# A change to a kernel

A Trainium2 kernel in raw Bass. Each change is traced through the code before it is run; then its result is given, and at the end why.

## The inputs

The reference program's inputs, by name, type and shape:

~~~text
x: float32 [2, 1024, 256]
ctx_1024: float32 [2, 64, 256]
mask_BxS2_bf1: bool [2, 64]
mask_SxS2_bk1: bool [1024, 64]
mask_BxSxS2_ik1: int32 [2, 1024, 64]
g_xattn: float32 [4]
g_ffn: float32 [4]
L0_xattn_Wq: float32 [256, 256]
L0_xattn_bq: float32 [256]
L0_xattn_Wk: float32 [256, 256]
L0_xattn_bk: float32 [256]
L0_xattn_Wv: float32 [256, 256]
L0_xattn_bv: float32 [256]
L0_xattn_Wo: float32 [256, 256]
L0_xattn_bo: float32 [256]
L0_xattn_gamma: float32 [256]
L0_xattn_beta: float32 [256]
L0_ffn_Wr: float32 [256, 8]
L0_ffn_br: float32 [8]
L0_ffn_W1: float32 [8, 256, 1024]
L0_ffn_b1: float32 [8, 1024]
L0_ffn_W2: float32 [8, 1024, 256]
L0_ffn_b2: float32 [8, 256]
L1_xattn_Wq: float32 [256, 256]
L1_xattn_bq: float32 [256]
L1_xattn_Wk: float32 [256, 256]
L1_xattn_bk: float32 [256]
L1_xattn_Wv: float32 [256, 256]
L1_xattn_bv: float32 [256]
L1_xattn_Wo: float32 [256, 256]
L1_xattn_bo: float32 [256]
L1_ffn_Wg: float32 [8, 256, 1024]
L1_ffn_Wu: float32 [8, 256, 1024]
L1_ffn_Wd: float32 [8, 1024, 256]
L2_xattn_Wq: float32 [256, 256]
L2_xattn_Wk: float32 [256, 256]
L2_xattn_Wv: float32 [256, 256]
L2_xattn_wq_h: float32 [256, 16]
L2_xattn_bq_h: float32 [16]
L2_xattn_wk_h: float32 [256, 16]
L2_xattn_bk_h: float32 [16]
L2_xattn_wv_h: float32 [256, 16]
L2_xattn_bv_h: float32 [16]
L2_xattn_Wo: float32 [256, 256]
L2_ffn_router_w: float32 [8, 256]
L2_ffn_w1: float32 [8, 256, 1024]
L2_ffn_b1: float32 [8, 1024]
L2_ffn_w2: float32 [8, 1024, 256]
L2_ffn_b2: float32 [8, 256]
L3_xattn_wq_kernel: float32 [256, 256]
L3_xattn_wq_bias: float32 [256]
L3_xattn_wk_kernel: float32 [256, 256]
L3_xattn_wk_bias: float32 [256]
L3_xattn_wv_kernel: float32 [256, 256]
L3_xattn_wv_bias: float32 [256]
L3_xattn_wo_kernel: float32 [256, 256]
L3_xattn_wo_bias: float32 [256]
L3_ffn_gate_w: float32 [256, 8]
L3_ffn_gate_b: float32 [8]
L3_ffn_w1: float32 [8, 256, 1024]
L3_ffn_b1: float32 [8, 1024]
L3_ffn_w2: float32 [8, 1024, 256]
L3_ffn_b2: float32 [8, 256]
~~~

## The kernel

This version passes the check below. Parts that the changes do not touch are left out, as marked.

~~~python
from contextlib import ExitStack
import numpy as np
import concourse.bass as bass
from concourse import mybir
ALU = mybir.AluOpType
ACT = mybir.ActivationFunctionType
AX = mybir.AxisListType
F32 = mybir.dt.float32
F32R = mybir.dt.float32r
BF16 = mybir.dt.bfloat16
U8 = mybir.dt.uint8
I32 = mybir.dt.int32
U32 = mybir.dt.uint32
P = 128
B, SEQ, D = 2, 1024, 256
S2 = 64
T = B * SEQ
NT = T // P
TB = NT // B
KD = D // P
GROUP = 4
GT = GROUP * P
NG = NT // GROUP
H, HD = 16, 16
HC = P // HD
PAIRS = H // 2
VC = 2 * HD + 2
E = 8
F = 1024
FC = F // P
LN_EPS = 1e-5
BIG = 3.0e38
MASKED = {1: -10000.0, 2: -1.0e9, 3: -1.0e9}
HALF = F // 2
FH = HALF // P
UNITS = 2 * E
SLOTS = 3 * P
CAP = {0: 256, 2: 384, 3: 320}
ITEMS = {0: T // 256 + E - 1, 2: E, 3: E}
IR = {0: 256, 2: 384, 3: 384}
TOPK = {0: 1, 2: 1, 3: 2}
LOW_ON_VECTOR = {0: True, 2: True, 3: True}
LAG = 3
MAX_TILES = 32
FAR = float(1 << 20)
PIECE = 1024
def build(nc, a, out, subs):
    with ExitStack() as ctx:
        def sb(name, shape, dt=F32, stack=ctx):
            return stack.enter_context(nc.sbuf_tensor(name, shape, dt))
        def sem(name):
            return ctx.enter_context(nc.semaphore(name))
        xs = sb("xs", [P, NT, D])
        lnx = sb("lnx", [P, NT, D])
        xT = sb("xT", [P, KD, T])
        ident = sb("ident", [P, P])
        ones = sb("ones", [P, 1])
# ... lines 58 to 72 left out
        ps = ctx.enter_context(nc.psum_tensor("ps", [P, 8, 512], F32))
# ... lines 74 to 99 left out
        x_tok = nc.dram_tensor("x_tok", (T, D), F32, kind="Internal").ap()
        y_tok = {l: nc.dram_tensor(f"y_tok{l}", (TOPK[l] * T, D), F32, kind="Internal").ap() for l in TOPK}
# ... lines 102 to 109 left out
            def asb(name, shape, dt=F32):
                return sb(name, shape, dt, attn_mem)
# ... lines 112 to 114 left out
            bmask = asb("bmask", [P, NT, S2])
            mask8 = asb("mask8", [P, TB, S2], U8)
            mask32 = asb("mask32", [P, NT, S2], I32)
            sc = asb("sc", [P, 2, H, S2])
            smax = asb("smax", [P, 2, H])
            pt = asb("pt", [P, PAIRS, P])
# ... lines 121 to 124 left out
            kblk = sb("kblk", [P, B, KD, HC, S2], stack=mha_mem)
            vblk = sb("vblk", [P, B, PAIRS, VC], stack=mha_mem)
            kt = sb("kt", [P, KD, P], stack=mha_mem)
            qt = sb("qt", [P, 2, KD, P], stack=mha_mem)
# ... lines 129 to 142 left out
            def asb(name, shape, dt=F32):
                return sb(name, shape, dt, a0_mem)
# ... lines 145 to 178 left out
        m_kv, m_kt, m_kblk, m_q, m_qt, m_s, m_min, m_max, m_sub, m_exp = (
            sem(f"m_{n}") for n in ("kv", "kt", "kblk", "q", "qt", "s", "min", "max", "sub", "exp"))
        m_ptr, m_pta, m_ptd, m_av, m_rs, m_oh, m_otr, m_ot, m_proj, m_bo = (
            sem(f"m_{n}") for n in ("ptr", "pta", "ptd", "av", "rs", "oh", "otr", "ot", "proj", "bo"))
# ... lines 183 to 193 left out
        def row(v, n):
            return v.rearrange("(o n) -> o n", o=1).to_broadcast([P, n])
        def col(v):
            return v
        block = ctx.enter_context(nc.Block())
        x_dram = a["x"].rearrange("b (t p) d -> p (b t) d", p=P)
        BIAS = {0: 96, 1: 64, 3: 64}
        bias_at = {0: 96, 1: 160, 3: 224}
        COUNTS = {f"ffn{l}": (4 * ITEMS[l], ITEMS[l], ITEMS[l] * FC, ITEMS[l]) for l in ITEMS}
        COUNTS["ffn1"] = (3 * UNITS, UNITS, UNITS * NG * FH, 0)
        PIECES, CHUNKS, EXPERTS = {}, {}, {}
# ... lines 205 to 214 left out
        MOE = [l for l in (0, 2, 3) if f"ffn{l}" in subs]
        FETCHED, MC, ROW_MOVES, HOT = {}, {}, {}, {}
# ... lines 217 to 222 left out
        PRIMED = 4
        WAT = {layer: i + 1 for i, layer in enumerate(l for l in (0, 1, 2, 3) if f"attn{l}" in subs)}
        MASKS = {layer: i + 1 for i, layer in enumerate(l for l in (1, 2, 3) if f"attn{l}" in subs)}
        N = {name: i for i, name in enumerate(subs)}
        @block.sync
        def _(sp):
# ... lines 229 to 234 left out
            def load_moe():
                for l in (0, 2, 3):
                    sp.dma_start(wr[:, l, :, :], a[f"router{l}"].rearrange("(k p) e -> p k e", p=P)).then_inc(in_moe, 16)
                    sp.dma_start(b1c[:, l, :], a[f"b1_{l}"]).then_inc(in_moe, 16)
                    sp.dma_start(b2c[:, l, :], a[f"b2_{l}"]).then_inc(in_moe, 16)
                sp.dma_start(rb[:, 0, :], row(a["L0_ffn_br"], E)).then_inc(in_moe, 16)
                sp.dma_start(rb[:, 3, :], row(a["L3_ffn_gate_b"], E)).then_inc(in_moe, 16)
                sp.wait_ge(zeroed, 1)
                for l in (2, 3):
                    for h in range(TOPK[l]):
                        sp.dma_start(y_tok[l].rearrange("(h p c) d -> h p (c d)", h=TOPK[l], p=P)[h],
                                     wraw[:, :, :].rearrange("p q c -> p (q c)")).then_inc(zeroed, 16)
            def expert_weights(layer, e, u, pieces=range(4)):
                w1, w2 = a[f"L{layer}_w1"], a[f"L{layer}_w2"]
                for q in pieces:
                    sp.wait_ge(w_lo, PIECES[f"ffn{layer}"] + 4 * u + q + 1)
                    if q < 2:
                        sp.dma_start(wraw[:, q, :], w1.rearrange("e (k p) f -> e k p f", p=P)[e, q]).then_inc(w_in[q], 16)
                    else:
                        sp.dma_start(wraw[:, q, :].rearrange("p (c d) -> p c d", c=4),
                                     w2.rearrange("e (h c p) d -> e h p c d", h=2, p=P)[e, q - 2]).then_inc(w_in[q], 16)
            def keep_tokens(layer):
                for g in range(NG):
                    sp.wait_ge(ln_done, NT * N[f"ffn{layer}"] + GROUP * (g + 1))
                    sp.dma_start(x_tok.rearrange("(t p) d -> p t d", p=P)[:, g * GROUP:(g + 1) * GROUP, :],
                                 lnx[:, g * GROUP:(g + 1) * GROUP, :]).then_inc(ln_kept, 16)
            def moe(layer):
                items, tiles = ITEMS[layer], IR[layer] // P
                def expert_of(e):
                    return sp.value_load(item_expert[0:1, bass.ds(e, 1)], min_val=0, max_val=E - 1) if layer == 0 else e
# ... lines 265 to 276 left out
            def load_wat(n):
                if n > 0:
                    before = max(l for l in range(n) if f"attn{l}" in N)
                    sp.wait_ge(x_done, NT * (N[f"attn{before}"] + 1))
                for i in range(4):
                    sp.dma_start(wat[:, i, :, :], a[f"attn{n}"][i].rearrange("(k p) e -> p k e", p=P)).then_inc(in_wat, 16)
# ... lines 283 to 287 left out
            def load_vectors(layer, n):
                sp.wait_ge(x_done, NT * n)
                for i, v in enumerate(("bv", "bo")):
                    sp.dma_start(brow[:, i, :], row(a[f"L{layer}_{v}"], D)).then_inc(in_bias, 16)
                for i, v in enumerate(("bq", "bk")):
                    sp.dma_start(bcol[:, KD * i:KD * (i + 1)], a[f"L{layer}_{v}"]).then_inc(in_bias, 16)
                if layer == 1:
                    sp.dma_start(mask8[:, 0:B, :], a["mask_BxS2_bf1"].rearrange("(o b) s -> o b s", o=1).to_broadcast([P, B, S2])).then_inc(in_mask, 16)
                else:
                    sp.dma_start(mask32[:, :, :], a["mask_BxSxS2_ik1"].rearrange("b (t p) s -> p (b t) s", p=P)).then_inc(in_mask, 16)
            def stream_ffn1():
                with sp.Fori(0, E) as e:
                    for half in range(2):
                        for q, src in enumerate((a["L1_ffn_Wg"], a["L1_ffn_Wu"], a["L1_ffn_Wd"])):
                            sp.wait_ge(w_lo, PIECES["ffn1"] + 6 * e + 3 * half + q + 2)
                            if q < 2:
                                sp.dma_start(wraw[:, q, :].rearrange("p (k f) -> p k f", k=KD),
                                             src.rearrange("e (k p) (h f) -> e h p k f", p=P, h=2)[e, half]).then_inc(w_in[q], 16)
                            else:
                                sp.dma_start(wraw[:, q, :].rearrange("p (c d) -> p c d", c=FH),
                                             src.rearrange("e (h c p) d -> e h p c d", h=2, p=P)[e, half]).then_inc(w_in[q], 16)
            def load_attn2(n):
                sp.wait_ge(x_done, NT * n)
                sp.dma_start(wh[:, :, :, :], a["attn2_heads"].rearrange("i (k p) j -> p i k j", p=P)).then_inc(in_a2, 16)
                sp.dma_start(bh[:, :], a["attn2_bias"]).then_inc(in_a2, 16)
                sp.dma_start(bvh[:, :], row(a["L2_xattn_bv_h"], HD)).then_inc(in_a2, 16)
                sp.dma_start(mask8[:, :, :], a["mask_SxS2_bk1"].rearrange("(t p) s -> p t s", p=P)).then_inc(in_mask, 16)
# ... lines 315 to 347 left out
        def _(pool):
            pool.memset(ident[:, :], 0.0).then_inc(const_done, 1)
            pool.memset(ones[:, :], 1.0).then_inc(const_done, 1)
            pool.memset(eps[:, :], LN_EPS).then_inc(const_done, 1)
# ... lines 352 to 356 left out
            pool.affine_select(out=hmask[:, :], in_=hmask[:, :], compare_op=ALU.is_ge, fill=0.0,
                               base=0, pattern=[[-HD, HC]], channel_multiplier=1).then_inc(const_done, 1)
            pool.wait_ge(const_done, 7)
            pool.affine_select(out=hmask[:, :], in_=hmask[:, :], compare_op=ALU.is_ge, fill=0.0,
                               base=HD - 1, pattern=[[HD, HC]], channel_multiplier=-1).then_inc(const_done, 1)
            pool.memset(wraw[:, :, :], 0.0).then_inc(zeroed, 1)
            pool.memset(ones_b[:, :], 1.0).then_inc(const_done, 1)
            pool.memset(tri[:, :], 1.0).then_inc(const_done, 1)
            pool.iota(desc[:, :], pattern=[[-1, E]], base=E, channel_multiplier=0, allow_small_or_imprecise_dtypes=True).then_inc(const_done, 1)
            pool.iota(first_row[:, :], pattern=[[SLOTS, E]], base=-1, channel_multiplier=0, allow_small_or_imprecise_dtypes=True).then_inc(const_done, 1)
            pool.iota(steps[:, :], pattern=[[IR[0], E]], base=0, channel_multiplier=0, allow_small_or_imprecise_dtypes=True).then_inc(const_done, 1)
            pool.iota(item_no[:, :], pattern=[[1, NT]], base=0, channel_multiplier=0, allow_small_or_imprecise_dtypes=True).then_inc(const_done, 1)
            pool.iota(lane[:, :], pattern=[[1, P]], base=0, channel_multiplier=0).then_inc(const_done, 1)
            pool.iota(tile_no[:, :], pattern=[[1, MAX_TILES]], base=0, channel_multiplier=0).then_inc(const_done, 1)
            pool.iota(token_code[:, :, :].rearrange("p c t -> p (c t)"), pattern=[[P, 2 * NT]], base=-2 * T, channel_multiplier=0, allow_small_or_imprecise_dtypes=True).then_inc(const_done, 1)
            pool.iota(own_lane[:, :], pattern=[[0, 1]], base=0, channel_multiplier=1, allow_small_or_imprecise_dtypes=True).then_inc(const_done, 1)
            pool.wait_ge(const_done, 18)
            pool.memset(steps[:, 0:1], -1.0).then_inc(const_done, 1)
# ... lines 375 to 395 left out
            def mha(layer, m, n):
                pool.wait_ge(x_done, NT * n)
                for r in range(2):
                    pool.tensor_copy(ctxD[:, :, :, r, :], ctxT[:, :, :].rearrange("p k (b s) -> p k b s", b=B)).then_inc(m_tab, 1)
                pool.memset(vblk[:, :, :, :], 0.0).then_inc(m_tab, 1)
                pool.wait_ge(m_tab, 5 * m + 3)
                for r in range(2):
                    pool.memset(vblk[r * S2:(r + 1) * S2, :, :, 2 * HD + r:2 * HD + r + 1], 1.0).then_inc(m_tab, 1)
                pool.wait_ge(m_tab, 5 * m + 5)
                pool.wait_ge(in_bias, bias_at[layer])
# ... lines 406 to 415 left out
            def split(layer, ppu):
                def unit(u, s):
                    pool.wait_ge(w_used, u + 1)
                    for q in range(ppu):
                        done = PIECES[layer] + u * ppu + q + 1
                        pool.wait_ge(w_in[q], 16 * (LOADS[layer][q] + u + 1))
                        pool.tensor_tensor(whi[:, s, q, :], wraw[:, q, :], zero[:, :].to_broadcast([P, PIECE]), ALU.add).then_inc(w_hi, 1)
                        pool.wait_ge(w_hi, done)
                        pool.tensor_tensor(wlo[:, s, q, :], wraw[:, q, :], whi[:, s, q, :].bitcast(F32), ALU.subtract).then_inc(w_lo, 1)
                with pool.Fori(0, COUNTS[layer][1], 2) as u:
                    for s in range(2):
                        unit(u + s, s)
# ... lines 428 to 430 left out
                def lower(u, q):
                    pool.wait_ge(w_hi, PIECES[name] + 4 * u + q + 1)
                    pool.tensor_tensor(wlo[:, u % 2, q, :], wraw[:, q, :], whi[:, u % 2, q, :].bitcast(F32), ALU.subtract).then_inc(w_lo, 1)
                def gather(e):
                    if e >= 2:
                        pool.wait_ge(x_tr, EXPERTS[name] + e - 1)
                    for j in range(tiles):
                        pool.indirect_dma_start(out=x_row[:, e % 2, j, :], out_offset=None, in_=x_tok,
                                                in_offset=bass.IndirectOffsetOnAxis(ap=x_idx[:, e * tiles + j:e * tiles + j + 1], axis=0),
                                                bounds_check=T - 1, oob_is_err=False).then_inc(x_in[e % 2], 16)
                def scatter(e):
                    pool.wait_ge(y_copied, EXPERTS[name] + e + 1)
                    for j in range(tiles):
                        pool.indirect_dma_start(out=y_tok[layer],
                                                out_offset=bass.IndirectOffsetOnAxis(ap=y_idx[:, e * tiles + j:e * tiles + j + 1], axis=0),
                                                in_=y_row[:, e % 2, j, :], in_offset=None,
                                                bounds_check=TOPK[layer] * T - 1, oob_is_err=False).then_inc(y_st[e % 2], 16)
# ... lines 448 to 487 left out
        def _(pe):
            def mm(out_, lhsT, rhs, start, stop):
                return pe.matmul(out_, lhsT, rhs, start=start, stop=stop)
# ... lines 491 to 518 left out
                def query(s):
                    j, b = divmod(s, B)
                    blk = slice((j + b * (NG // B)) * GT, (j + b * (NG // B) + 1) * GT)
                    for c in range(KD):
                        for k in range(KD):
                            last = mm(ps[:, c, :], wat[:, 0, k, c * P:(c + 1) * P], xT[:, k, blk], k == 0, k == KD - 1)
                    last.then_inc(a0_q, 1)
# ... lines 526 to 549 left out
                            last = mm(ps[:, 4 + t // 2, (t % 2) * D:(t % 2 + 1) * D], q_o[:, c, t * P:(t + 1) * P],
                                      wat[:, 3, c, :], c == 0, c == KD - 1)
                    last.then_inc(a0_proj, 1)
            attn0()
            def mha(layer, m, n):
                pe.wait_ge(in_wat, 64 * WAT[layer])
                pe.wait_ge(m_tab, 5 * m + 2)
                pe.wait_ge(x_done, NT * n)
                for c in range(KD):
                    for k in range(KD):
                        mm(ps[:, 4, c * P:(c + 1) * P], wat[:, 1, k, c * P:(c + 1) * P], ctxT[:, k, :], k == 0, k == KD - 1)
                for b in range(B):
                    for k in range(KD):
                        last = mm(ps[:, 5, b * D:(b + 1) * D], ctxD[:, k, b, :, :], wat[:, 2, k, :], k == 0, k == KD - 1)
                last.then_inc(m_kv, 1)
                turn_norm(n)
                pe.wait_ge(xt_done, NG * (n + 1))
                pe.wait_ge(m_kblk, 8 * (m + 1))
                pe.wait_ge(m_tab, 5 * (m + 1))
                base = NT * m
                def query(i):
                    for c in range(KD):
                        for k in range(KD):
                            last = mm(ps[:, 0, c * P:(c + 1) * P], wat[:, 0, k, c * P:(c + 1) * P], xT[:, k, bass.ts(i, P)], k == 0, k == KD - 1)
                    last.then_inc(m_q, 1)
                def scores(i, first=False):
                    pe.wait_ge(m_qt, 2 * (base + i + 1))
                    if not first:
                        pe.wait_ge(m_min, base + i)
                    for c in range(KD):
                        last = mm(ps[:, 1 + c, :], qt[:, 0, c, :], kblk[:, i // TB, c, :, :], True, True)
                    last.then_inc(m_s, 1)
                def turn_probs(i, j):
                    pe.wait_ge(m_exp, base + i + 1)
                    for q in range(PAIRS):
                        last = pe.transpose(ps[:, 3 + q // 4, (q % 4) * P:(q % 4 + 1) * P], sc[:, j, 2 * q:2 * q + 2, :], ident[:, :])
                    last.then_inc(m_ptr, 1)
                def values(i):
                    pe.wait_ge(m_pta, base + i + 1)
                    pe.wait_ge(m_ptd, base + i + 1)
                    for q in range(PAIRS):
                        last = mm(ps[:, 5, q * VC:(q + 1) * VC], pt[:, q, :], vblk[:, i // TB, q, :], True, True)
                    last.then_inc(m_av, 1)
                def turn_heads(i):
                    pe.wait_ge(m_oh, base + i + 1)
                    for c in range(KD):
                        last = pe.transpose(ps[:, 6, c * P:(c + 1) * P], oh[:, c * P:(c + 1) * P], ident[:, :])
                    last.then_inc(m_otr, 1)
                def output(i):
                    pe.wait_ge(m_ot, base + i + 1)
                    if n > 0 or not isinstance(i, int) or i > 0:
                        pe.wait_ge(x_done, NT * n + i)
                    for c in range(KD):
                        last = mm(ps[:, 7, 0:D], ot[:, c, :], wat[:, 3, c, :], c == 0, c == KD - 1)
                    last.then_inc(m_proj, 1)
                def step(i, j, first=False, ahead=True):
                    if ahead:
                        query(i + 2)
                    turn_probs(i, j)
                    if not first:
                        turn_heads(i - 1)
                    if ahead:
                        scores(i + 2)
                    if not first:
                        output(i - 1)
                    values(i)
                query(0)
                scores(0, True)
                query(1)
                scores(1)
                step(0, 0, first=True)
                with pe.Fori(1, NT - 4, 2) as i:
                    step(i, 1)
                    step(i + 1, 0)
                step(NT - 3, 1)
                step(NT - 2, 0, ahead=False)
                step(NT - 1, 1, ahead=False)
                turn_heads(NT - 1)
                output(NT - 1)
            def ffn1(n):
                shared = CHUNKS["ffn1"]
                turn_norm(n, wide=True)
                pe.wait_ge(xt_done, NG * n + 3)
                pe.wait_ge(xl_done, 3)
                def up(c, s, f, blk, start=False, left=False):
                    if not (start and f < 2):
                        pe.wait_ge(f_h, c - 1)
                    tok = bass.ts(blk, GT)
                    for q in range(2):
                        for k in range(KD):
                            w = slice(k * HALF + f * P, k * HALF + (f + 1) * P)
                            o = ps[:, (f % 2) * 2 + q, :]
                            first = mm(o, whi[:, s, q, w], xTh[:, k, tok], k == 0, False)
                            if left and q == k == 0:
                                first.then_inc(w_used, 1)
                            mm(o, whi[:, s, q, w], xTl[:, k, tok], False, False)
                            last = mm(o, wlo[:, s, q, w], xTh[:, k, tok], False, k == KD - 1)
                    last.then_inc(f_up, 1)
                def down(c, s, f):
                    pe.wait_ge(f_lo, shared + c + 1)
                    if f == 0:
                        pe.wait_ge(f_yevac, c // FH + 1)
                    for d in range(KD):
                        w = slice(f * D + d * P, f * D + (d + 1) * P)
                        o = ps[:, 4 + d, :]
                        mm(o, whi[:, s, 2, w], h_hi[:, f, :], f == 0, False)
                        mm(o, whi[:, s, 2, w], h_lo[:, f, :], False, False)
                        last = mm(o, wlo[:, s, 2, w], h_hi[:, f, :], False, f == FH - 1)
                    last.then_inc(f_used, 1)
# ... lines 659 to 698 left out
                def router(g):
                    pe.wait_ge(xt_done, NG * n + g + 1)
                    for i in range(g * GROUP, (g + 1) * GROUP):
                        for k in range(KD):
                            last = mm(ps[:, 4, i * E:(i + 1) * E], xT[:, k, i * P:(i + 1) * P], wr[:, layer, k, :], k == 0, k == KD - 1)
                    if g == NG - 1:
                        last.then_inc(r_logits, 1)
# ... lines 706 to 725 left out
                def turn_rows(e, s):
                    pe.wait_ge(x_in[s], 16 * (ROW_MOVES[layer][s] + tiles) + 8 * tiles * (e - s))
                    for k in range(KD):
                        for j in range(tiles):
                            last = pe.transpose(ps[:, 6 + k, j * P:(j + 1) * P], x_row[:, s, j, k * P:(k + 1) * P], ident[:, :])
                    last.then_inc(x_tr, 1)
# ... lines 732 to 761 left out
                def turn_back(e, s):
                    pe.wait_ge(y_out, PRIMED + EXPERTS[name] + e + 1)
                    for j in range(tiles):
                        for k in range(KD):
                            o = ps[:, 6 + j // 2, (j % 2) * D + k * P:(j % 2) * D + (k + 1) * P]
                            last = pe.transpose(o, y_t[:, k, j * P:(j + 1) * P], ident[:, :])
                    last.then_inc(y_tr, 1)
# ... lines 769 to 799 left out
            def attn2(n):
# ... lines 801 to 839 left out
                for i in range(NT + 1):
                    if i < NT:
                        if i >= 2:
                            pe.wait_ge(a2_act, 3 + NG + i - 1)
                        pe.transpose(ps[:, 2 + i % 2, 0:P], oh8[:, i, :, :], ident[:, :]).then_inc(a2_pe, 1)
                    if i > 0:
                        pe.wait_ge(a2_act, 3 + NG + i)
                        if i > 2:
                            pe.wait_ge(x_done, NT * n + i - 2)
                        mm(ps[:, 4 + (i - 1) % 2, 0:D], ot8[:, (i - 1) % 2, :], wo8[:, :], True, True).then_inc(a2_pe, 1)
            if "attn2" in N:
                attn2(N["attn2"])
# ... lines 852 to 858 left out
        def _(act):
            act.wait_ge(in_gate, 32)
            act.activation(gates[:, :], gates_raw[:, :], ACT.Tanh).then_inc(gates_done, 1)
            act.wait_ge(ctx_tr, 1)
            act.activation(ctxT[:, :, :], ps[:, 7, 0:D].rearrange("p (k s) -> p k s", k=KD), ACT.Copy).then_inc(ctxT_done, 1)
            def std(n):
                act.wait_ge(var_done, n + 1)
                act.activation(st_std[:, :], st_var[:, :], ACT.Sqrt, bias=eps[:, :]).then_inc(std_done, 1)
            def copy_turned(n, dst, wide=False):
                for g in range(NG):
                    act.wait_ge(tr_done, NG * n + g + 1)
                    act.activation(dst[:, :, g * GT:(g + 1) * GT], ps[:, (g if wide else g % 2) * 2:(g if wide else g % 2) * 2 + 2, :],
                                   ACT.Copy).then_inc(xt_done, 1)
            act.wait_ge(const_done, 8)
            std(0)
            copy_turned(0, xT)
            act.wait_ge(a0_kmin, 1)
            act.activation(k0_min[:, :], k0_min[:, :], ACT.Exp).then_inc(a0_kexp, 1)
            with act.Fori(0, NG // B) as j:
                for b in range(B):
                    s = j * B + b
                    act.wait_ge(a0_q, s + 1)
                    act.wait_ge(a0_num, s + 1)
                    for c in range(KD):
                        act.wait_ge(a0_qmin, 2 * s + c + 1)
                        act.activation(q_relu[:, c, :], ps[:, c, :], ACT.Relu, bias=bcol0[:, c:c + 1]).then_inc(a0_qexp, 1)
                    act.activation(q_min[:, :, :], q_min[:, :, :], ACT.Exp).then_inc(a0_qexp, 1)
            std(1)
            def mha(layer, m, n):
                std(n + 1)
                act.wait_ge(m_kv, m + 1)
                act.wait_ge(in_bias, bias_at[layer])
                for c in range(KD):
                    act.activation(kt[:, c, :], ps[:, 4, c * P:(c + 1) * P], ACT.Identity, bias=bcol[:, KD + c:KD + c + 1]).then_inc(m_kt, 1)
                copy_turned(n, xT)
                base = NT * m
                def query(i):
                    act.wait_ge(m_q, base + i + 1)
                    for c in range(KD):
                        act.activation(qt[:, 0, c, :], ps[:, 0, c * P:(c + 1) * P], ACT.Identity, bias=bcol[:, c:c + 1]).then_inc(m_qt, 1)
                def exps(i, j):
                    act.wait_ge(m_sub, base + i + 1)
                    act.activation(sc[:, j, :, :], sc[:, j, :, :], ACT.Exp).then_inc(m_exp, 1)
                def probs(i):
                    act.wait_ge(m_ptr, base + i + 1)
                    act.activation(pt[:, 0:4, :], ps[:, 3, :].rearrange("p (q t) -> p q t", q=4), ACT.Copy).then_inc(m_pta, 1)
                def heads(i):
                    act.wait_ge(m_otr, base + i + 1)
                    act.activation(ot[:, :, :], ps[:, 6, 0:D].rearrange("p (c t) -> p c t", c=KD), ACT.Copy).then_inc(m_ot, 1)
                def step(i, j, first=False, queries=True, more=True):
                    if queries:
                        query(i + 2)
                    probs(i)
                    if not first:
                        heads(i - 1)
                    if more:
                        exps(i + 1, 1 - j)
                query(0)
                query(1)
                exps(0, 0)
                step(0, 0, first=True)
                with act.Fori(1, NT - 4, 2) as i:
                    step(i, 1)
                    step(i + 1, 0)
                step(NT - 3, 1)
                step(NT - 2, 0, queries=False)
                step(NT - 1, 1, queries=False, more=False)
                heads(NT - 1)
            def ffn1(n):
                shared = CHUNKS["ffn1"]
                std(n + 1)
                copy_turned(n, xTh, wide=True)
                def silu(c, f):
                    act.wait_ge(f_up, shared + c + 1)
                    act.activation(h_act[:, f % 2, :], ps[:, (f % 2) * 2, :], ACT.Silu).then_inc(f_act, 1)
                def upper(c, f):
                    act.wait_ge(f_h, c + 1)
                    act.wait_ge(f_used, shared + c - FH + 2)
                    act.activation(h_hi[:, f, :], h_32[:, f % 2, :], ACT.Copy).then_inc(f_hi, 1)
                for f in range(FH):
                    silu(f, f)
                    if f > 0:
                        act.wait_ge(f_h, f)
                        act.activation(h_hi[:, f - 1, :], h_32[:, (f - 1) % 2, :], ACT.Copy).then_inc(f_hi, 1)
                with act.Fori(1, UNITS * NG) as blk:
                    for f in range(FH):
# ... lines 945 to 947 left out
            def moe(layer, n):
# ... lines 949 to 951 left out
                def weights_upper(u, s, q):
                    act.wait_ge(w_in[q], 16 * (LOADS[name][q] + u + 1))
                    act.activation(whi[:, s, q, :], wraw[:, q, :], ACT.Copy).then_inc(w_hi, 1)
                for q in range(4):
                    weights_upper(0, 0, q)
# ... lines 957 to 960 left out
                def rows_upper(e, s):
                    act.wait_ge(x_tr, EXPERTS[name] + e + 1)
                    act.activation(xTh[:, :, s * GT * 2:s * GT * 2 + cap], ps[:, 6:8, 0:cap], ACT.Copy).then_inc(x_hi, 1)
                def hidden(e, f, ex, start=False):
                    c = CHUNKS[name] + e * FC + f
                    act.wait_ge(f_up, c + 1)
                    act.activation(ps[:, f % 2, 0:cap], ps[:, f % 2, 0:cap], func, bias=b1c[:, layer, bass.ds(ex * FC + f, 1)]).then_inc(m_act, 1)
                    act.wait_ge(m_act, MC[name] + e * FC + f + 1)
                    if not (start and f < 3):
                        act.wait_ge(f_used, c - FH + 2)
                    act.activation(h_hi[:, f % 4, 0:cap], ps[:, f % 2, 0:cap], ACT.Copy).then_inc(f_hi, 1)
                def expert(e, s, start=False, end=False):
                    ex = act.value_load(item_expert[0:1, bass.ds(e, 1)], min_val=0, max_val=E - 1) if layer == 0 else e
                    for f in range(FC):
                        hidden(e, f, ex, start)
                        if f % 2 == 0 and not end:
                            if f == 4 and not start:
                                act.wait_ge(f_used, CHUNKS[name] + e * FC + 1)
                            weights_upper(e + 1, 1 - s, f // 2)
                        if f == 1 and not end:
                            rows_upper(e + 1, 1 - s)
# ... lines 982 to 997 left out
            def attn2(n):
                std(n + 1)
                copy_turned(n, xT)
                act.wait_ge(a2_pe, 1)
                act.activation(wqkv[:, :, :, :], ps[:, 4, 0:3 * KD * HD].rearrange("p (i k j) -> p i k j", i=3, k=KD), ACT.Copy).then_inc(a2_act, 1)
                for g in range(NG):
                    act.wait_ge(a2_pe, 3 + g)
                    act.activation(qhT[:, g * GT:(g + 1) * GT], ps[0:HD, g, :], ACT.Identity, bias=bh[:, 0:1]).then_inc(a2_act, 1)
                act.wait_ge(a2_dve, 9)
                act.activation(sc[:, 0, :, :], sc[:, 0, :, :], ACT.Exp).then_inc(a2_act, 1)
                act.wait_ge(a2_pe, 8)
                act.activation(pt[:, 0:4, :], ps[:, 6, :].rearrange("p (q t) -> p q t", q=4), ACT.Copy).then_inc(a2_act, 1)
                for i in range(NT):
                    act.wait_ge(a2_pe, 9 + (2 * i if i else 1))
                    act.activation(ot8[:, i % 2, :], ps[:, 2 + i % 2, 0:P], ACT.Copy).then_inc(a2_act, 1)
            if "attn2" in N:
                attn2(N["attn2"])
# ... lines 1015 to 1021 left out
        def _(dve):
            links = [0]
            def link(ins):
                links[0] += 1
                ins.then_inc(link_s, 1)
                dve.wait_ge(link_s, links[0])
# ... lines 1028 to 1040 left out
            def norm(n):
                stats(n + (n > 0))
                for i in range(NT):
                    dve.tensor_scalar(lnx[:, i, :], xs[:, i, :], st_mean[:, i:i + 1], st_rstd[:, i:i + 1],
                                      ALU.subtract, ALU.mult).then_inc(ln_done, 1)
            def next_stats(n, i):
                if n + 1 < len(subs):
                    dve.wait_ge(x_done, NT * n + i + 1)
                    dve.bn_stats(bn[:, i, :], xs[:, i, :]).then_inc(bn_done, 1)
# ... lines 1050 to 1056 left out
            link(dve.tensor_tensor(k0[:, :], ps[:, 4, 0:D], brow0[:, 0, :], ALU.add))
            dve.tensor_scalar(k0_min[:, :], k0[:, :], 0.0, None, ALU.min).then_inc(a0_kmin, 1)
            dve.tensor_tensor(v0[:, :], ps[:, 5, 0:D], brow0[:, 1, :], ALU.add).then_inc(a0_k, 1)
            dve.wait_ge(a0_kexp, 1)
# ... lines 1061 to 1066 left out
            def tiles_of(s):
                j, b = divmod(s, B)
                return range((j + b * (NG // B)) * GROUP, (j + b * (NG // B) + 1) * GROUP)
            def residual(s):
                dve.wait_ge(a0_proj, s + 1)
                for t, tile in enumerate(tiles_of(s)):
                    dve.tensor_tensor(lnx[:, tile, :], lnx[:, tile, :], ps[:, 4 + t // 2, (t % 2) * D:(t % 2 + 1) * D],
                                      ALU.add).then_inc(a0_res, 2 if t == GROUP - 1 else 1)
            def sums(s):
                dve.wait_ge(a0_res, 8 * (s + 1))
                for tile in tiles_of(s):
                    dve.bn_stats(bn[:, tile, :], lnx[:, tile, :]).then_inc(bn_done, 1)
            for s in range(NG):
                dve.wait_ge(a0_q, s + 1)
                for c in range(KD):
                    dve.tensor_scalar(q_min[:, c, :], ps[:, c, :], bcol0[:, c:c + 1], 0.0, ALU.add, ALU.min).then_inc(a0_qmin, 1)
                dve.wait_ge(a0_qexp, 3 * s + 3)
                dve.tensor_tensor(q_relu[:, :, :], q_relu[:, :, :], q_min[:, :, :], ALU.add).then_inc(a0_den, 1)
# ... lines 1085 to 1107 left out
                    next_stats(0, i - 1)
            next_stats(0, NT - 1)
            def mha(layer, m, n):
                norm(n)
                dve.wait_ge(m_kt, KD * (m + 1))
                for b in range(B):
                    for c in range(KD):
                        dve.tensor_tensor(kblk[:, b, c, :, :], kt[:, c, b * S2:(b + 1) * S2].unsqueeze(1).to_broadcast([P, HC, S2]),
                                          hmask[:, :].unsqueeze(2).to_broadcast([P, HC, S2]), ALU.mult).then_inc(m_kblk, 1)
                dve.wait_ge(m_kv, m + 1)
                dve.wait_ge(m_tab, 5 * m + 3)
                dve.wait_ge(in_bias, bias_at[layer])
                for b in range(B):
                    for r in range(2):
                        h = slice(r * S2, (r + 1) * S2)
                        dve.tensor_tensor(vblk[h, b, :, r * HD:(r + 1) * HD],
                                          ps[h, 5, b * D:(b + 1) * D].rearrange("p (q r d) -> p q r d", r=2, d=HD)[:, :, r, :],
                                          brow[h, 0, :].rearrange("p (q r d) -> p q r d", r=2, d=HD)[:, :, r, :],
                                          ALU.add).then_inc(m_kblk, 1)
                dve.wait_ge(in_mask, 16 * MASKS[layer])
                if layer == 1:
                    nb = B
                    src = mask8[:, 0:B, :]
                else:
                    nb = NT
                    src = mask32[:, :, :]
                link(dve.tensor_scalar(bmask[:, 0:nb, :], src, 0.0, BIG, ALU.not_equal, ALU.mult))
                link(dve.tensor_scalar(bmask[:, 0:nb, :], bmask[:, 0:nb, :], MASKED[layer], None, ALU.add))
                base = NT * m
                def bound(i, j):
                    dve.wait_ge(m_s, base + i + 1)
                    row_ = i // TB if layer == 1 else i
                    dve.tensor_tensor(sc[:, j, :, :], ps[:, 1:3, :].rearrange("p c (h s) -> p (c h) s", h=HC),
                                      bmask[:, bass.ds(row_, 1), :].to_broadcast([P, H, S2]), ALU.min).then_inc(m_min, 1)
                def maxima(i, j):
                    dve.wait_ge(m_min, base + i + 1)
                    dve.tensor_reduce(smax[:, j, :], sc[:, j, :, :], AX.X, ALU.max).then_inc(m_max, 1)
                def probs(i):
                    dve.wait_ge(m_ptr, base + i + 1)
                    dve.tensor_copy(pt[:, 4:8, :], ps[:, 4, :].rearrange("p (q t) -> p q t", q=4)).then_inc(m_ptd, 1)
                def heads(i):
                    av = ps[:, 5, 0:PAIRS * VC].rearrange("p (q v) -> p q v", q=PAIRS)
                    dve.wait_ge(m_av, base + i + 1)
                    dve.reciprocal(rsum[:, :, :], av[:, :, 2 * HD:VC]).then_inc(m_rs, 1)
                    dve.wait_ge(m_rs, base + i + 1)
                    dve.tensor_tensor(oh[:, :].rearrange("p (q r d) -> p q r d", r=2, d=HD),
                                      av[:, :, 0:2 * HD].rearrange("p q (r d) -> p q r d", r=2),
                                      rsum[:, :, :].unsqueeze(3).to_broadcast([P, PAIRS, 2, HD]), ALU.mult).then_inc(m_oh, 1)
                def residual(i):
                    dve.wait_ge(m_proj, base + i + 1)
                    dve.scalar_tensor_tensor(out=xs[:, i, :], in0=ps[:, 7, 0:D], scalar=gates[:, layer:layer + 1], in1=xs[:, i, :],
                                             op0=ALU.mult, op1=ALU.add).then_inc(x_done, 1)
                def step(i, j, first=False, ahead=True):
                    probs(i)
                    if ahead:
                        bound(i + 2, j)
                    if not first:
                        residual(i - 1)
                    heads(i)
                    if not first:
                        next_stats(n, i - 1)
                    if ahead:
                        maxima(i + 2, j)
                for j in range(2):
                    bound(j, j)
                    maxima(j, j)
                dve.wait_ge(m_bo, (NT + 1) * (m + 1))
                step(0, 0, first=True)
                with dve.Fori(1, NT - 4, 2) as i:
                    step(i, 1)
# ... lines 1178 to 1191 left out
                def product(c, f, start=False):
                    dve.wait_ge(f_act, c + 1)
                    if not start:
                        dve.wait_ge(f_hi, shared + c - 1)
                        dve.wait_ge(f_lo, shared + c - 1)
                    dve.tensor_tensor(h_32[:, f % 2, :], h_act[:, f % 2, :], ps[:, (f % 2) * 2 + 1, :], ALU.mult).then_inc(f_h, 1)
                def lower(c, f):
                    dve.wait_ge(f_hi, shared + c + 1)
                    dve.tensor_tensor(h_lo[:, f, :], h_32[:, f % 2, :], h_hi[:, f, :].bitcast(F32), ALU.subtract).then_inc(f_lo, 1)
                def add_up(blk, first=False):
                    dve.wait_ge(f_used, shared + blk * FH + FH + 1)
                    dve.wait_ge(f_yevac, blk + 1)
                    tok = bass.ts(blk % NG, GT)
                    if first:
                        dve.tensor_copy(xT[:, :, tok], ps[:, 4:6, :]).then_inc(f_yevac, 1)
                        return
                    dve.tensor_tensor(xT[:, :, tok], xT[:, :, tok], ps[:, 4:6, :], ALU.add).then_inc(f_yevac, 1)
# ... lines 1209 to 1212 left out
                def block_steps(blk, first=False):
                    for f in range(FH):
                        product(blk * FH + f, f)
                        lower(blk * FH + f - 1, (f - 1) % FH)
                        if f == 1:
                            add_up(blk - 1, first)
# ... lines 1219 to 1231 left out
            def per_token(v, k=E):
                return v.unsqueeze(2).to_broadcast([P, NT, k])
            def per_expert(v):
                return v.unsqueeze(1).to_broadcast([P, NT, E])
            def choose(top, oh):
                link(dve.tensor_reduce(top, r_p[:, :, :], AX.X, ALU.max))
                link(dve.tensor_tensor(r_key[:, :, :], r_p[:, :, :], per_token(top), ALU.is_equal))
                link(dve.tensor_tensor(r_key[:, :, :], r_key[:, :, :], per_expert(desc[:, :]), ALU.mult))
                link(dve.tensor_reduce(r_k[:, :], r_key[:, :, :], AX.X, ALU.max))
                link(dve.tensor_tensor(oh, r_key[:, :, :], per_token(r_k[:, :]), ALU.is_equal))
            def first_rows_of_items():
                def pair(u, v, op):
                    return dve.tensor_tensor(r_grid[:, :, :], u.unsqueeze(2).to_broadcast([P, NT, E]), v.unsqueeze(1).to_broadcast([P, NT, E]), op)
                def square(u, v, op):
                    return dve.tensor_tensor(r_grid[:, 0:E, :], u.unsqueeze(2).to_broadcast([P, E, E]), v.unsqueeze(1).to_broadcast([P, E, E]), op)
# ... lines 1247 to 1253 left out
                link(dve.tensor_reduce(r_m[:, :], r_grid[:, :, :], AX.X, ALU.add))
                dve.tensor_scalar(item_expert[:, :], r_m[:, :], float(E - 1), None, ALU.min).then_inc(r_item, 1)
                link(dve.tensor_tensor(r_count[:, :], r_upto[:, :], r_items[:, :], ALU.subtract))
                link(dve.tensor_scalar(r_count[:, :], r_count[:, :], float(IR[0]), -1.0, ALU.mult, ALU.add))
                return r_count[:, :]
            def route(layer, nth):
# ... lines 1260 to 1297 left out
                def per_tile(v):
                    return v.rearrange("p c t -> p (c t)").unsqueeze(2).to_broadcast(tokens)
# ... lines 1300 to 1308 left out
                for c in range(TOPK[layer]):
                    for g in range(NG):
                        four = slice(g * GROUP, (g + 1) * GROUP)
                        dve.tensor_tensor(hot_lane[:, c, four, :], r_in[:, c, four].unsqueeze(2).to_broadcast([P, GROUP, P]),
                                          lane[:, :].unsqueeze(1).to_broadcast([P, GROUP, P]), ALU.is_equal).then_inc(r_hot, 1)
                dve.wait_ge(r_tok, nth + 1)
                link(dve.tensor_scalar(r_tokens[:, 0:used], ps[:, 7, 0:used], float(TOPK[layer] * T), None, ALU.add))
# ... lines 1316 to 1319 left out
            def moe(layer, n):
# ... lines 1321 to 1330 left out
                def rows_lower(e, s):
                    dve.wait_ge(x_hi, EXPERTS[name] + e + 1)
                    tok = slice(s * GT * 2, s * GT * 2 + cap)
                    dve.tensor_tensor(xTl[:, :, tok], ps[:, 6:8, 0:cap], xTh[:, :, tok].bitcast(F32), ALU.subtract).then_inc(x_lo, 1)
                def lower(e, f):
                    dve.wait_ge(f_hi, CHUNKS[name] + e * FC + f + 1)
                    dve.tensor_tensor(h_lo[:, f % 4, 0:cap], ps[:, f % 2, 0:cap], h_hi[:, f % 4, 0:cap].bitcast(F32), ALU.subtract).then_inc(f_lo, 1)
                def output(e, s):
                    ex = dve.value_load(item_expert[0:1, bass.ds(e, 1)], min_val=0, max_val=E - 1) if layer == 0 else e
                    dve.wait_ge(f_used, CHUNKS[name] + (e + 1) * FC + 1)
                    dve.tensor_tensor(y_t[:, :, 0:cap], ps[:, 2 + 2 * s:4 + 2 * s, 0:cap],
                                      b2c[:, layer, bass.ds(ex * KD, KD)].unsqueeze(2).to_broadcast([P, KD, cap]), ALU.add).then_inc(y_out, 1)
                def output_rows(e, s):
                    dve.wait_ge(y_tr, EXPERTS[name] + e + 1)
                    dve.wait_ge(y_st[s], 16 + 16 * ROW_MOVES[layer][s] + 8 * tiles * (e - s))
                    two = ps[:, 6, :].rearrange("p (j d) -> p j d", j=2)
                    dve.tensor_copy(y_row[:, s, 0:tiles - 1, :], two[:, 0:tiles - 1, :]).then_inc(y_half, 1)
                    dve.wait_ge(y_half, EXPERTS[name] + e + 1)
                    dve.tensor_copy(y_row[:, s, tiles - 1, :], ps[:, 7, 0:D] if tiles == 3 else two[:, 1, :]).then_inc(y_copied, 1)
                def weights_lower(u, s, q):
                    dve.wait_ge(w_hi, PIECES[name] + 4 * u + q + 1)
                    dve.tensor_tensor(wlo[:, s, q, :], wraw[:, q, :], whi[:, s, q, :].bitcast(F32), ALU.subtract).then_inc(w_lo, 1)
                def expert(e, s, start=False, end=False):
                    for f in range(FC):
                        lower(e, f)
                        if LOW_ON_VECTOR[layer] and f % 2 == 1 and not end:
                            weights_lower(e + 1, 1 - s, f // 2)
                        if f == LAG - 1 and not start:
                            output(e - 1, 1 - s)
                        if f == LAG + 2 and not start:
                            output_rows(e - 1, 1 - s)
                        if f == 1 and not end:
                            rows_lower(e + 1, 1 - s)
# ... lines 1364 to 1395 left out
            def attn2(n):
# ... lines 1397 to 1401 left out
                dve.wait_ge(a2_act, 1)
                dve.tensor_scalar(bmask[:, 0:TB, :], bmask[:, 0:TB, :], MASKED[2], None, ALU.add).then_inc(a2_dve, 1)
                dve.wait_ge(in_a2, 48)
                dve.wait_ge(a2_pool, 3)
# ... lines 1406 to 1411 left out
                for b in range(B):
                    dve.tensor_tensor(sc[:, 0, b * TB:(b + 1) * TB, :], ps[:, 4 + b, :].rearrange("p (t s) -> p t s", t=TB),
                                      bmask[:, 0:TB, :], ALU.min).then_inc(a2_dve, 1)
                dve.wait_ge(a2_dve, 7)
                dve.tensor_reduce(smax[:, 0, :], sc[:, 0, :, :], AX.X, ALU.max).then_inc(a2_dve, 1)
                dve.wait_ge(a2_dve, 8)
                dve.tensor_tensor(sc[:, 0, :, :], sc[:, 0, :, :], smax[:, 0, :].unsqueeze(2).to_broadcast([P, H, S2]), ALU.subtract).then_inc(a2_dve, 1)
                dve.wait_ge(a2_pe, 8)
                dve.tensor_copy(pt[:, 4:8, :], ps[:, 7, :].rearrange("p (q t) -> p q t", q=4)).then_inc(a2_dve, 1)
                dve.wait_ge(a2_pe, 9)
                av = ps[:, 0:2, 0:PAIRS * (HD + 1)].rearrange("p r (q v) -> p r q v", q=PAIRS)
# ... lines 1423 to 1443 left out
ATTN = {0: [f"L0_xattn_W{n}" for n in "qkvo"], 1: [f"L1_xattn_W{n}" for n in "qkvo"], 3: [f"L3_xattn_w{n}_kernel" for n in "qkvo"]}
INS = ["x", "ctx_1024", "mask_BxS2_bf1", "mask_SxS2_bk1", "mask_BxSxS2_ik1", "g_xattn", "g_ffn",
       "L0_xattn_bk", "L0_xattn_bv", "L0_xattn_bo", "L0_xattn_gamma", "L0_xattn_beta",
       "L2_xattn_bv_h", "L0_ffn_br", "L3_ffn_gate_b", "L1_ffn_Wg", "L1_ffn_Wu", "L1_ffn_Wd"]
SUBS = ["attn0", "ffn0", "attn1", "ffn1", "attn2", "ffn2", "attn3", "ffn3"]
def kernel(**inputs):
    import concourse.bacc as bacc
    from concourse.bass_utils import run_bass_kernel_spmd as run
    def arr(n):
        return np.ascontiguousarray(inputs[n])
    def cols(n):
        return np.ascontiguousarray(arr(n).reshape(-1, P).T)
# ... lines 1456 to 1475 left out
    a = {n: nc.dram_tensor(f"in_{n}", v.shape, mybir.dt.from_np(v.dtype), kind="ExternalInput").ap() for n, v in arrays.items()}
    arrays = {f"in_{n}": v for n, v in arrays.items()}
    out = nc.dram_tensor("out", (B, SEQ, D), F32, kind="ExternalOutput").ap()
# ... lines 1479 to 1482 left out
~~~

## The check

Each version is built for the chip and then run in the instruction-level simulator with its race detector on. The run must end, and the outputs must be finite and agree with the reference within bounds. A version can fail by a data race, a semaphore race, a deadlock, NaN or inf, wrong values, a read of memory that it has not written, or a refusal by the build. The simulator fills memory that was never written with NaN and refuses most reads of bytes that still belong to an earlier tile. The race detector takes semaphore waits and drains, with what follows from them, as order. Queue order serves between TensorE's matmuls and transposes, except in the row-tile case below; on another engine it does not order a compute instruction's write after an earlier compute instruction's read, whatever the distance. It also counts as data races, when nothing orders them, two engines on one PSUM bank and 32-partition quadrant, reads included; two matmuls from different row tiles of one tiling mode into one bank and quadrant; and two Pool instructions in which different Q7 cores both read or both write the same 16 partitions, the cores being counted from each operand's start partition. A wait on an engine's compute instruction covers its earlier compute instructions. Most reads of SBUF or PSUM bytes last written under another tensor's name are refused, padding included.

## Change 1, to the kernel above

~~~diff
--- before.py
+++ after.py
@@ -24,6 +24,7 @@
 H, HD = 16, 16
 HC = P // HD
 PAIRS = H // 2
+STRIPS = P // (2 * HD)
 VC = 2 * HD + 2
 E = 8
 F = 1024
@@ -577,18 +578,22 @@
                     if not first:
                         pe.wait_ge(m_min, base + i)
                     for c in range(KD):
-                        last = mm(ps[:, 1 + c, :], qt[:, 0, c, :], kblk[:, i // TB, c, :, :], True, True)
-                    last.then_inc(m_s, 1)
+                        for r in range(STRIPS):
+                            d = slice(r * 2 * HD, (r + 1) * 2 * HD)
+                            last = mm(ps[:, 1 + r, c * P:(c + 1) * P], qt[d, 0, c, :], kblk[d, i // TB, c, 2 * r:2 * r + 2, :], True, True)
+                            if c == KD - 1:
+                                last.then_inc(m_s, 1)
                 def turn_probs(i, j):
                     pe.wait_ge(m_exp, base + i + 1)
                     for q in range(PAIRS):
-                        last = pe.transpose(ps[:, 3 + q // 4, (q % 4) * P:(q % 4 + 1) * P], sc[:, j, 2 * q:2 * q + 2, :], ident[:, :])
+                        last = pe.transpose(ps[:, 1 + q // 2, (2 + q % 2) * P:(3 + q % 2) * P], sc[:, j, 2 * q:2 * q + 2, :], ident[:, :])
                     last.then_inc(m_ptr, 1)
                 def values(i):
                     pe.wait_ge(m_pta, base + i + 1)
                     pe.wait_ge(m_ptd, base + i + 1)
                     for q in range(PAIRS):
-                        last = mm(ps[:, 5, q * VC:(q + 1) * VC], pt[:, q, :], vblk[:, i // TB, q, :], True, True)
+                        heads = q % KD * STRIPS + q // KD
+                        last = mm(ps[:, 5, heads * VC:(heads + 1) * VC], pt[:, q, :], vblk[:, i // TB, heads, :], True, True)
                     last.then_inc(m_av, 1)
                 def turn_heads(i):
                     pe.wait_ge(m_oh, base + i + 1)
@@ -618,10 +623,8 @@
                 query(1)
                 scores(1)
                 step(0, 0, first=True)
-                with pe.Fori(1, NT - 4, 2) as i:
-                    step(i, 1)
-                    step(i + 1, 0)
-                step(NT - 3, 1)
+                for i in range(1, NT - 2):
+                    step(i, i % 2)
                 step(NT - 2, 0, ahead=False)
                 step(NT - 1, 1, ahead=False)
                 turn_heads(NT - 1)
@@ -901,7 +904,7 @@
                     act.activation(sc[:, j, :, :], sc[:, j, :, :], ACT.Exp).then_inc(m_exp, 1)
                 def probs(i):
                     act.wait_ge(m_ptr, base + i + 1)
-                    act.activation(pt[:, 0:4, :], ps[:, 3, :].rearrange("p (q t) -> p q t", q=4), ACT.Copy).then_inc(m_pta, 1)
+                    act.activation(pt[:, 0:4, :].rearrange("p (r q) t -> p r (q t)", r=2), ps[:, 1:3, 2 * P:4 * P], ACT.Copy).then_inc(m_pta, 1)
                 def heads(i):
                     act.wait_ge(m_otr, base + i + 1)
                     act.activation(ot[:, :, :], ps[:, 6, 0:D].rearrange("p (c t) -> p c t", c=KD), ACT.Copy).then_inc(m_ot, 1)
@@ -1135,16 +1138,17 @@
                 link(dve.tensor_scalar(bmask[:, 0:nb, :], bmask[:, 0:nb, :], MASKED[layer], None, ALU.add))
                 base = NT * m
                 def bound(i, j):
-                    dve.wait_ge(m_s, base + i + 1)
+                    dve.wait_ge(m_s, STRIPS * (base + i + 1))
                     row_ = i // TB if layer == 1 else i
-                    dve.tensor_tensor(sc[:, j, :, :], ps[:, 1:3, :].rearrange("p c (h s) -> p (c h) s", h=HC),
-                                      bmask[:, bass.ds(row_, 1), :].to_broadcast([P, H, S2]), ALU.min).then_inc(m_min, 1)
+                    dve.tensor_tensor(sc[:, j, :, :].rearrange("p (r k) s -> p r k s", r=STRIPS),
+                                      ps[:, 1:1 + STRIPS, 0:2 * P].rearrange("p r (k s) -> p r k s", s=S2),
+                                      bmask[:, bass.ds(row_, 1), :].unsqueeze(2).to_broadcast([P, STRIPS, H // STRIPS, S2]), ALU.min).then_inc(m_min, 1)
                 def maxima(i, j):
                     dve.wait_ge(m_min, base + i + 1)
                     dve.tensor_reduce(smax[:, j, :], sc[:, j, :, :], AX.X, ALU.max).then_inc(m_max, 1)
                 def probs(i):
                     dve.wait_ge(m_ptr, base + i + 1)
-                    dve.tensor_copy(pt[:, 4:8, :], ps[:, 4, :].rearrange("p (q t) -> p q t", q=4)).then_inc(m_ptd, 1)
+                    dve.tensor_copy(pt[:, 4:8, :].rearrange("p (r q) t -> p r (q t)", r=2), ps[:, 3:5, 2 * P:4 * P]).then_inc(m_ptd, 1)
                 def heads(i):
                     av = ps[:, 5, 0:PAIRS * VC].rearrange("p (q v) -> p q v", q=PAIRS)
                     dve.wait_ge(m_av, base + i + 1)
~~~

### Trace

1. Hunks in order.
- Constant `STRIPS = P // (2 * HD)` = 4.
- PE `scores`: eight 32-row matmuls into banks 1..4, columns 0:256; four `m_s` increments per tile.
- PE `turn_probs`: transposes move from banks 3, 4 to banks 1..4, columns 256:512.
- PE `values`: slot `q` of `pt` is paired with `vblk` pair `heads`; bank 5.
- PE loop: `Fori` replaced by Python `range(1, NT - 2)`.
- ACT `probs`: reads `ps[:, 1:3, 2 * P:4 * P]` into `pt[:, 0:4]`.
- DVE `bound`: waits `m_s` at four times the count, reads banks 1..4, columns 0:256, writes `sc` as (r, k).
- DVE `probs`: reads `ps[:, 3:5, 2 * P:4 * P]` into `pt[:, 4:8]`.

2. Operands of `scores`. `qt[d, 0, c, :]` is [32, 128], and `kblk[d, b, c, 2r:2r+2, :]` is [32, 2, 64]. Both start at partition 32r, giving 0, 32, 64, 96. The output is [128, 128] fp32 inside one bank. The Trainium skill, "TensorE: Matmul & The Clock Gate", allows row tile positions 0/32/64/96 taken from the operands' start partitions. Do two row tiles share a bank? Strip r writes only bank 1 + r, for both c, so they do not. `start=True` for c = 1 clears only bits, and nothing accumulates in these banks.

3. Head order. With HC = 8, partition strip r holds heads 2r and 2r+1 of chunk c, and `hmask` zeroes the other head's 16 rows. Bank 1 + r, column c·128 + hh·64 holds head 8c + 2r + hh. `bound` maps k = 2c + hh, so the `sc` slot is 4r + 2c + hh. Slot pair q = 2r + c holds global pair 4c + r. `heads = q % KD * STRIPS + q // KD` gives q=0→0, q=1→4, q=2→1, q=7→7, which equals 4c + r. The transposes put q in bank 1 + q//2 at column (2 + q%2)·128. ACT's (r q) view of banks 1, 2 returns q = 0..3, and DVE's view of banks 3, 4 returns q = 4..7. The arithmetic agrees with the old layout.

4. `m_s` counts. Four increments per tile, and `bound(i)` waits for 4·(base + i + 1): 4 for tile 0, 8 for tile 1, 64 at i = 15 for m = 0. All come from PE matmuls, which complete in program order, so each value has one meaning. The count closes.

5. Loop. The old code ran i = 1..12 in `Fori(1, 12, 2)` and then `step(13, 1)`. The new `range(1, 14)` runs 1..13 with j = i % 2. These are the same steps.

6. Old bank ownership: banks 1, 2 for scores (PE writes, DVE `bound` reads); bank 3 for ACT `probs`; bank 4 for DVE `probs`. New ownership: banks 1..4 each carry scores in the low half and transposed probabilities in the high half. The Trainium skill, "PSUM — Partial Sum Buffer", warns that two engines on one bank and quadrant collide even at disjoint columns, reads included. All these accesses span 128 partitions, so every pair across engines needs an order.

7. PE `turn_probs(0)` against DVE `bound(1)`. The PE prologue is `query(0)`, `scores(0)`, `query(1)`, `scores(1)`, then step 0: `query(2)`, `turn_probs(0, 0)`. `scores(1)` waits `m_min >= base + 1`, which covers `bound(0)` only. `turn_probs(0)` waits `m_exp >= base + 1`, the exp of tile 0, which waits `m_sub >= base + 1`. DVE order is `bound(0)`, `maxima(0)`, `bound(1)`, `maxima(1)`. The producer of `m_sub` is left out. The printed chain runs from `maxima(0)`, and no printed wait on it names `bound(1)`. `turn_probs(0)` now writes banks 1..4 while `bound(1)` reads banks 1..4. This is open on the printed lines, but it depends partly on unseen ones.

8. PE `scores(i + 2)` against ACT `probs(i)`. Step 0 on PE: `query(2)`, `turn_probs(0)`, `scores(2)`, `values(0)`. `scores(2)` waits `m_qt >= 2 * (base + 3)` and `m_min >= base + 2`.
- ACT step 0 runs `query(2)` and then `probs(0)`. The `m_qt` wait is met by `query(2)`, which precedes `probs(0)`, so it does not cover the copy.
- `m_min >= base + 2` is `bound(1)` of the DVE prologue, which comes before any `probs`.
- `m_pta` is waited on only in `values(0)`, after `scores(2)`.

ACT `probs(0)` starts on `m_ptr >= base + 1` and reads banks 1, 2. At the same point PE goes straight from the transposes to `scores(2)`, writing bank 1 (r = 0) and bank 2 (r = 1). No wait links the two in either direction. In the old code `probs` read bank 3 and the scores wrote banks 1, 2, so no wait was needed. Every wait of both instructions is printed, and the pair is unordered.

9. The same pair on DVE. DVE `probs(0)` waits only `m_ptr >= base + 1` and reads banks 3, 4. `scores(2)` writes bank 3 (r = 2) and bank 4 (r = 3), with `m_ptd` unwaited until `values(0)`. This is a second unordered pair on the first step.

10. Middle trip, i = 5. PE runs `turn_heads(4)` before `scores(7)`. It waits `m_oh >= base + 5`, which is DVE `heads(4)`, issued in step 4 before `probs(5)`. `scores(7)` waits `m_qt` for ACT `query(7)`, issued before ACT `probs(5)`, and `m_min >= base + 7`, which is `bound(6)` from step 4. Neither `probs(5)` is covered, so the conflict repeats. On the last steps, 14 and 15, `ahead=False` removes `scores` and the conflict with it.

11. ACT `probs(i)` against DVE `bound(i + 2)`, both reading banks 1, 2. `bound(2)` waits `m_s >= 4 * (base + 3)`, following `scores(2)`, which step 8 shows is not after ACT `probs(0)`. This gives a read against a read on one bank, also unordered.

12. Remaining places. `turn_probs(i + 1)` follows `values(i)` on PE, which waited `m_pta` and `m_ptd`, so the high halves are not overwritten early. Bank 4 earlier held K for ACT's `kt` copy. `scores(0)` follows `m_kblk >= 8 * (m + 1)`, whose DVE writers waited `m_kt`, so that reuse is closed. Banks 1..3 from `turn_norm` are covered by the `xt_done` wait. No SBUF tensor is added. The new DVE operands of `bound` have three free dimensions and one PSUM input.

13. Weighing. The values, the counts and the loop are consistent. The operand shapes match what the hardware allows, though a refusal of the strip at partition 96 by the builder cannot be excluded from the printed lines. The first possible fault is step 7, which depends on unseen lines. The certain faults are steps 8 and 9: `scores(2)` writes banks 1..4 with no order against the ACT and DVE `probs(0)` reads of those banks, in the first step of the first `mha` call. The forecast is a PSUM bank conflict reported as a data race.

Verdict before the run: it fails with a data race (chance of passing: 4 in 100).

### Result

The version failed with a data race.

~~~text
PsumBankConflict: PSUM bank conflict (core 0): PE WRITE(ps) and the earlier DVE READ(ps) both use PSUM bank 1, partitions 0-31, and nothing orders them: the earlier instruction is DVE instruction #535 and engine PE is only synchronized with DVE instructions through #534.
Prior Instruction I-8781 : DVE TensorTensor wait:S[m_s]>=8 out=[dt.float32@sc_set+1024:[[2048, 128], [1, 1024]]] in=[dt.float32@ps_set+512:[[4096, 128], [512, 4], [1, 256]], dt.float32@bmask_set:[[1024, 128], [0, 4], [0, 4], [1, 64]]] op=AluOpType.min  update:S[m_min]++1
Current Instruction I-2255 :  PE Matmult wait:S[m_exp]>=1 out=[dt.float32@ps_set+768:[[4096, 128], [1, 128]]] in=[dt.float32@ident_set:[[128, 128], [1, 128]], dt.float32@sc_set:[[2048, 128], [1, 128]]] start_tensor_calc=True stop_tensor_calc=True is_transpose=True tile_size=(128, 128) tile_position=(0, 0) 
~~~

## Trying a fix

Step 7 left this pair open: `turn_probs(0)`, waiting `m_exp` at 1, meets `bound(1)`, DVE #535, waiting `m_s` at 8, in bank 1; PE knows DVE only through #534. It needs an `m_min` wait; steps 8, 9 and 11 need `m_pta` and `m_ptd` before `scores(i + 2)`.

~~~diff
--- before.py
+++ after.py
@@ -586,4 +586,5 @@
                 def turn_probs(i, j):
                     pe.wait_ge(m_exp, base + i + 1)
+                    pe.wait_ge(m_min, base + min(i + 2, NT))
                     for q in range(PAIRS):
                         last = pe.transpose(ps[:, 1 + q // 2, (2 + q % 2) * P:(3 + q % 2) * P], sc[:, j, 2 * q:2 * q + 2, :], ident[:, :])
@@ -615,4 +616,6 @@
                         turn_heads(i - 1)
                     if ahead:
+                        pe.wait_ge(m_pta, base + i + 1)
+                        pe.wait_ge(m_ptd, base + i + 1)
                         scores(i + 2)
                     if not first:
~~~

Transposes now follow `bound(i + 1)`, and `scores(i + 2)` follows both copies, so `bound(i + 2)` follows ACT `probs(i)` through `m_s`. The new waits ask for nothing that needs a later PE instruction: `bound(i + 1)` follows the previous step's scores, and the copies need only `m_ptr`. The cap at `NT` keeps tile 15 satisfiable. The remaining risk is the left-out `m_sub` and `m_bo` code, or a value fault in the strips; a pass is likely. Chance of passing: 87 in 100.

The patched version passed the check.

The pass confirms that the three waits suffice in the check; the patched version was not run on a chip. The patch cures the reported fault and keeps all four strips. It gives up overlap: transposes wait for the next tile's bound, and later scores for both copies. The `m_pta` and `m_ptd` waits were not tested alone. The forecast's "the copies need only `m_ptr`" is false for DVE tile 0, which also follows the `m_bo` wait. In every step a copy also follows the earlier waits of its own queue, such as `m_q` in ACT `query(i + 2)`. The producers of `m_sub` and `m_bo` are left out, and only the pass shows that they do not block.

## Why change 1 failed

The rule comes from the Trainium skill, "PSUM — Partial Sum Buffer": two engines on one bank and quadrant collide even at disjoint columns. On a chip an overlap in time raises `PSUM_COLLISION` and the reader mostly gets wrong data (not run).

Before the change, under the same waits, separate banks kept the two accesses apart: `bound` read `ps[:, 1:3, :]` and the transposes wrote `3 + q // 4`.

The trace in hindsight. Step 7 named the reported pair, and step 13 placed it first in time. Step 13 still rested the forecast on steps 8 and 9, which the run did not report.

Step 7 left the pair open because the producer of `m_sub` is left out. The message closes that doubt: nothing on the chain covers `bound(1)`. The doubt in step 13 about the strip at partition 96 is also settled, since the build accepted it.

The conflicts of steps 8 to 11 hold on the printed waits, but no run reported them. The patched version orders those pairs too.

To carry over. When a change packs two results of a pipelined loop into different columns of one PSUM bank, list every writer and reader of that bank on each engine and find the wait that orders each cross-engine pair. Start with the prologue, where the next tile's read is in flight while the current tile's write starts.
